# A change to a kernel

A Trainium2 kernel in raw Bass. Each change is traced through the code before it is run; then its result is given, and at the end why.

## The inputs

From the reference program:

~~~python
kernel_name = 'mk_decoder_postln_d1_seqx_r8_f940e2'
~~~

The reference program's inputs, by name, type and shape:

~~~text
x: float32 [16, 128, 256]
fside_S2_0: float32 [128]
ctx_2048: float32 [16, 128, 256]
L0_attn_wq: float32 [256, 256]
L0_attn_wk: float32 [256, 256]
L0_attn_wv: float32 [256, 256]
L0_attn_wo: float32 [256, 256]
L0_attn_fq1_w: float32 [16, 16]
L0_attn_fq1_b: float32 [16]
L0_attn_fq2_w: float32 [16, 16]
L0_attn_fq2_b: float32 [16]
L0_attn_fk1_w: float32 [16, 16]
L0_attn_fk1_b: float32 [16]
L0_attn_fk2_w: float32 [16, 16]
L0_attn_fk2_b: float32 [16]
L0_attn_norm_w: float32 [16]
L0_xattn_k: float32 [16, 256]
L0_ffn_gate_W_packed: int32 [2048, 128]
L0_ffn_gate_scales: float32 [2048, 8]
L0_ffn_up_W_packed: int32 [2048, 128]
L0_ffn_up_scales: float32 [2048, 8]
L0_ffn_down_W_packed: int32 [256, 1024]
L0_ffn_down_scales: float32 [256, 64]
~~~

## The kernel

This version passes the check below. Parts that the changes do not touch are left out, as marked.

~~~python
import concourse.bass as bass
from concourse import mybir
from contextlib import ExitStack
F32 = mybir.dt.float32
F32R = mybir.dt.float32r
I32 = mybir.dt.int32
ALU = mybir.AluOpType
ACT = mybir.ActivationFunctionType
AX = mybir.AxisListType
P = 128
B, S, D = 16, 128, 256
H, DK = 16, 16
NB = 4
G = B // NB
T = NB * S
KT = D // P
HT = 8
CH, CI = 16, 8
F = 2048
NT = F // P
QC = 256
NQ = F // QC
LN_EPS = 1e-5
RMS_EPS = 1e-5
def count(eng, sem, per_group, g, k):
    value = per_group * g + k
    if isinstance(value, int) and value <= 0:
        return
    eng.wait_ge(sem, value)
def decoder_layer(nc, x, xT, ctx, ctxT, wq, wk, wvT, woT, fT, bias, skip, toep,
# ... lines 31 to 36 left out
    with ExitStack() as stack:
        def sb(name, shape, dt=F32):
            return stack.enter_context(nc.sbuf_tensor(name, shape, dt))
        def sem(name):
            return stack.enter_context(nc.semaphore(name))
# ... lines 42 to 44 left out
        ffn_hi = sb("ffn_hi", [P, 3, 2, F], F32R)
        ffn_lo = sb("ffn_lo", [P, 3, 2, F], F32R)
        toep_sb = sb("toep_sb", [P, CH, 2 * P])
        ident = sb("ident", [P, P])
        causal = sb("causal", [P, P])
        head_one = sb("head_one", [P, HT, DK])
        head_mean = sb("head_mean", [P, P])
        skip_mat = sb("skip_mat", [P, CH, CI])
        head_sel = sb("head_sel", [P, HT])
        f_small = sb("f_small", [P, 4, DK])
        b_small = sb("b_small", [P, 6])
        skip_sb = sb("skip_sb", [P, 1])
        minus_half = sb("minus_half", [P, 1])
        act_bias = sb("act_bias", [P, 3])
        xT_sb = sb("xT_sb", [P, KT, T])
        x1T_sb = sb("x1T_sb", [P, KT, T])
        conv_sb = sb("conv_sb", [P, KT, NB, S])
        x_sb = sb("x_sb", [P, NB, D])
        ctxT_sb = sb("ctxT_sb", [P, KT, T])
        gate_q = sb("gate_q", [P, 2, T])
        o_sb = gate_q
        qT_sb = sb("qT_sb", [P, KT, T])
        ms_sb = qT_sb
        kT_sb = sb("kT_sb", [P, KT, T])
        prod_sb = kT_sb
        sc_sb = sb("sc_sb", [P, 2, 4, P])
        v_sb = sb("v_sb", [P, NB, HT, 3 * DK])
        ctx_sb = sb("ctx_sb", [P, NB, D])
        ve = sb("ve", [P, 3, NB])
        st = sb("st", [P, 3, NB, 6])
        mv = sb("mv", [P, 3, NB, 2])
        x2_sb = sb("x2_sb", [P, NB, D])
        qbd = sb("qbd", [P, 4, T])
        kv_sb = qbd[:, 0:2, :]
        z_sb = qbd[:, 2:4, :]
        psum = [stack.enter_context(nc.psum_tensor(f"bank{i}", [P, T], F32)) for i in range(8)]
        fb = psum[0:4]
        gate_ps, up_ps = psum[4], psum[5]
        down_ps = psum[6:8]
        def sems(*names):
            return [sem(n) for n in names]
        ld_fold, ld_wo, ld_toep, ld_small, ld_xT, ld_x, ld_ctxT, ld_ctx, stored = sems(
            "ld_fold", "ld_wo", "ld_toep", "ld_small", "ld_xT", "ld_x", "ld_ctxT", "ld_ctx", "stored")
        ld_w = sems("ld_w_even", "ld_w_odd")
        fold_mm, proj_mm, v_mm, s_mm, o_mm, ms_mm, wo_mm, x1T_mm = sems(
            "fold_mm", "proj_mm", "v_mm", "s_mm", "o_mm", "ms_mm", "wo_mm", "x1T_mm")
        y_mm, cT_mm, skip_mm, x2T_mm, gate_mm, up_mm, down_mm = sems(
            "y_mm", "cT_mm", "skip_mm", "x2T_mm", "gate_mm", "up_mm", "down_mm")
        fold_ready, q2_ready, v_ready, sq_ready, ms_ready, x1T_ready = sems(
            "fold_ready", "q2_ready", "v_ready", "sq_ready", "ms_ready", "x1T_ready")
        x2hi_ready, gelu_ready, ihi_ready, relu_ready, whi_ready = sems(
            "x2hi_ready", "gelu_ready", "ihi_ready", "relu_ready", "whi_ready")
        dve_const, bd_ready, qk_ready, qbd_ready, sm_ready, on_ready, z_ready, conv_ready = sems(
            "dve_const", "bd_ready", "qk_ready", "qbd_ready", "sm_ready", "on_ready", "z_ready", "conv_ready")
        half_ready, sk_ready, x2lo_ready, inter_ready = sems(
            "half_ready", "sk_ready", "x2lo_ready", "inter_ready")
        code_ready, sign_ready, scale_ready, sum4_ready, wlo_ready = sems(
            "code_ready", "sign_ready", "scale_ready", "sum4_ready", "wlo_ready")
        y_ready, st_ready, mv_ready, ve_ready, ln_ready = (
            sems(*[f"{n}{i}" for i in (1, 2, 3)]) for n in ("y_ready", "st_ready", "mv_ready", "ve_ready", "ln_ready"))
        x1_ready, x2_ready, res_ready = ln_ready
        filled, const_ready, pool_mask, rms_ready, kv_ready, prod_ready, ilo_ready, sum6_ready, deq_ready = sems(
# ... lines 107 to 109 left out
        with ExitStack() as early:
            def sbe(name, shape, dt=F32):
                return early.enter_context(nc.sbuf_tensor(name, shape, dt))
# ... lines 113 to 130 left out
        def channels(tile, kt, h):
            return tile[:, kt, :].rearrange("p (b c) -> p b c", c=S)[:, :, h * CI:(h + 1) * CI]
        def pairs(tile, i):
            return tile[:, i, :].rearrange("p (k b j i) -> p k b j i", k=KT, b=NB, i=CI)
        units = [(m, c) for m in range(3) for c in range(NQ)]
        NU = 2 * len(units)
        UPS = -(-NU // NT)
        packed = [(gate_p, gate_s), (up_p, up_s), (down_p, down_s)]
        slots = [[] for _ in range(NT)]
        slots[0] = [("proj", 0), ("proj", 1)]
        slots[1] = [("proj", 2), ("proj", 3), ("qbd", 0)]
        slots[2] = [("vproj", 0), ("proj", 4), ("proj", 5)]
        slots[3] = [("vproj", 1), ("proj", 6), ("proj", 7)]
        scores = [("score", u) for u in range(16)]
        slots[4] = scores[0:4] + [("qbd", 1)]
        slots[5] = scores[4:8] + [("qbd", 2)]
        slots[6] = scores[8:12] + [("qbd", 3)]
        slots[7] = scores[12:16] + [("score", 16), ("rms", 0)]
        slots[8] = [("rms", 1), ("outproj", 0), ("outproj", 1)]
        slots[9] = [("x1T", 0)]
        slots[10] = [("conv", h) for h in range(0, 3)]
        slots[11] = [("conv", h) for h in range(3, 6)]
        slots[12] = [("conv", h) for h in range(6, 9)]
        slots[13] = [("conv", h) for h in range(9, 12)]
        slots[14] = [("conv", h) for h in range(12, 15)]
        slots[15] = [("conv", 15)]
        def run(stages, g, slot):
            for name, k in slots[slot]:
                if name in stages:
                    stages[name](g, k)
        def schedule(eng, front, finish, ffn, tail, unpack):
            for s in range(NT):
                for n in range(UPS * s, UPS * (s + 1)):
                    unpack(n)
                run(front, 0, s)
            for n in range(UPS * NT, NU + 2):
                unpack(n)
            finish(0)
            with eng.Fori(1, G) as g:
                for s in range(NT):
                    ffn(g - 1, s)
                    run(front, g, s)
                tail(g - 1)
                finish(g)
            for s in range(NT):
                ffn(G - 1, s)
            tail(G - 1)
        block = stack.enter_context(nc.Block())
        @block.sync
        def _(sp):
            def load(g):
                tok, seq = (g * T, g * NB) if isinstance(g, int) else (sp.snap(g * T), sp.snap(g * NB))
                count(sp, proj_mm, 8, g, 0)
                sp.dma_start(xT_sb[:], xT_v[:, :, bass.ds(tok, T)]).then_inc(ld_xT, 16)
                if isinstance(g, int):
                    sp.wait_ge(fold_mm, 4)
                count(sp, z_ready, 16, g, 0)
                sp.dma_start(ctxT_sb[:], ctxT_v[:, :, bass.ds(tok, T)]).then_inc(ld_ctxT, 16)
                count(sp, x2_ready, NB, g, 0)
                sp.dma_start(x_sb[:], x_v[:, bass.ds(seq, NB), :]).then_inc(ld_x, 16)
                sp.dma_start(ctx_sb[:], ctx_v[:, bass.ds(seq, NB), :]).then_inc(ld_ctx, 16)
            def store(g):
                at = sp.snap(g * NB) if not isinstance(g, int) else g * NB
                count(sp, res_ready, NB, g, NB)
                sp.dma_start(out_v[:, bass.ds(at, NB), :], x2_sb[:]).then_inc(stored, 16)
            sp.dma_start(f_small[:], fT.rearrange("n p e -> p n e")).then_inc(ld_small, 16)
            sp.dma_start(b_small[:, 0:5], bias).then_inc(ld_small, 16)
            sp.dma_start(skip_sb[:], skip).then_inc(ld_small, 16)
            sp.dma_start(raw_wq, wq.rearrange("(k p) n -> p k n", p=P)).then_inc(ld_fold, 16)
            sp.dma_start(raw_wk, wk.rearrange("(k p) n -> p k n", p=P)).then_inc(ld_fold, 16)
            sp.dma_start(wv_sb[:], wvT.rearrange("(k p) n -> p k n", p=P)).then_inc(ld_wo, 16)
            sp.dma_start(wo_sb[:], woT.rearrange("(k p) n -> p k n", p=P)).then_inc(ld_wo, 16)
            load(0)
            sp.dma_start(toep_sb[:], toep.rearrange("h p n -> p h n")).then_inc(ld_toep, 16)
            with sp.Fori(1, G) as g:
                load(g)
                store(g - 1)
            store(G - 1)
            sp.wait_ge(stored, 16 * G)
        @block.gpsimd
        def _(pool):
            def fetch(u):
                m, c = units[u]
                codes, scales = packed[m]
                pool.dma_start(raw_w[:, u % 2, :], codes[:, c * QC:(c + 1) * QC]).then_inc(ld_w[u % 2], 16)
                src = scales[:, c * QC:(c + 1) * QC].unsqueeze(1).broadcast_to([HT, P // HT, QC])
                pool.dma_start(raw_s[:, u % 2, :], src).then_inc(ld_w[u % 2], 16)
            fetch(0)
            fetch(1)
            nc.gpsimd.memset(ident[:], 0.0).then_inc(filled, 1)
            nc.gpsimd.memset(causal[:], 1.0).then_inc(filled, 1)
            nc.gpsimd.memset(head_one[:], 1.0).then_inc(filled, 1)
            nc.gpsimd.memset(skip_mat[:], 1.0).then_inc(filled, 1)
            nc.gpsimd.memset(minus_half[:], -0.5).then_inc(filled, 1)
            nc.gpsimd.memset(v_sb[:], 0.0).then_inc(filled, 1)
            nc.gpsimd.memset(act_bias[:, 0:1], RMS_EPS).then_inc(filled, 1)
            nc.gpsimd.memset(act_bias[:, 1:2], -0.5).then_inc(filled, 1)
            nc.gpsimd.memset(act_bias[:, 2:3], -1.5).then_inc(filled, 1)
            pool.wait_ge(filled, 9)
            masks = ((head_one, HT, DK), (skip_mat, CH, CI))
            for tile, n, w in masks:
                nc.gpsimd.affine_select(out=tile[:], in_=tile[:], compare_op=ALU.is_ge, fill=0.0, base=0,
                                        pattern=[[-w, n], [0, w]], channel_multiplier=1).then_inc(pool_mask, 1)
            pool.wait_ge(pool_mask, 2)
            for tile, n, w in masks:
                nc.gpsimd.affine_select(out=tile[:], in_=tile[:], compare_op=ALU.is_ge, fill=0.0, base=w - 1,
# ... lines 237 to 239 left out
            nc.gpsimd.affine_select(out=causal[:], in_=causal[:], compare_op=ALU.is_ge, fill=0.0,
                                    base=0, pattern=[[1, P]], channel_multiplier=-1).then_inc(const_ready, 1)
            def unpack(step):
                n = step - 1
                if n < 0 or n >= NU:
                    return
                pool.wait_ge(relu_ready, 2 * n + 2)
                pool.wait_ge(sum4_ready, n + 1)
                nc.gpsimd.tensor_tensor(relu6[:, n % 2], relu4[:, n % 2], relu6[:, n % 2], ALU.subtract)\
                    .then_inc(sum6_ready, 1)
                pool.wait_ge(sum6_ready, n + 1)
                pool.wait_ge(scale_ready, n + 1)
                if n >= 2:
                    pool.wait_ge(whi_ready, n - 1)
                    pool.wait_ge(wlo_ready, n - 1)
                nc.gpsimd.tensor_tensor(weight[:, n % 2], relu6[:, n % 2], sgn_scale[:, n % 2], ALU.mult)\
                    .then_inc(deq_ready, 1)
                if n % 2 and n // 2 + 2 < len(units):
                    fetch(n // 2 + 2)
            def rms(g, mt):
                count(pool, ms_ready, 2, g, mt + 1)
                nc.gpsimd.tensor_tensor(ms_sb[:, mt, :], ms_sb[:, mt, :], minus_half[:].broadcast_to([P, T]),
                                        ALU.pow).then_inc(rms_ready, 1)
            def rstd(g, ln):
                count(pool, ve_ready[ln], 2, g, 2)
                nc.gpsimd.tensor_tensor(ve[:, ln, :], ve[:, ln, :], minus_half[:].broadcast_to([P, NB]),
                                        ALU.pow).then_inc(rstd_ready[ln], 1)
            def outproj(g, j):
                if j == 1:
                    rstd(g, 0)
            def x1T(g, _):
                count(pool, x1_ready, NB, g, NB)
                count(pool, ld_ctx, 16, g, 16)
                count(pool, s_mm, 16, g, 16)
                nc.gpsimd.tensor_tensor(prod_sb[:].rearrange("p k t -> p (k t)"),
                                        x_sb[:].rearrange("p b f -> p (b f)"),
                                        ctx_sb[:].rearrange("p b f -> p (b f)"), ALU.mult).then_inc(prod_ready, 1)
            def conv(g, h):
                if h == 0:
                    count(pool, ld_ctxT, 16, g, 16)
                    count(pool, x1T_ready, 2, g, 2)
                    count(pool, s_mm, 16, g, 16)
                if h >= 2:
                    count(pool, y_mm, 16, g, h - 1)
                for kt in range(KT):
                    v_i = channels(x1T_sb, kt, h).unsqueeze(2).broadcast_to([P, NB, CI, CI])
                    c_j = channels(ctxT_sb, kt, h).unsqueeze(3).broadcast_to([P, NB, CI, CI])
                    nc.gpsimd.tensor_tensor(pairs(kv_sb, h % 2)[:, kt], v_i, c_j, ALU.mult).then_inc(kv_ready, 1)
            def finish(g):
                rstd(g, 1)
            def ffn(g, n):
                count(pool, ihi_ready, NT, g, n + 1)
                if n >= 2:
                    count(pool, down_mm, NT, g, n - 1)
                nc.gpsimd.tensor_tensor(inter_lo[:, n % 2, :], inter[:], inter_hi[:, n % 2, :].bitcast(F32),
                                        ALU.subtract).then_inc(ilo_ready, 1)
            def tail(g):
                rstd(g, 2)
            schedule(pool, {"rms": rms, "outproj": outproj, "x1T": x1T, "conv": conv}, finish, ffn, tail, unpack)
        @block.scalar
        def _(act):
            for i in range(4):
                act.wait_ge(fold_mm, i + 1)
                nc.scalar.activation(fold_w[:, i].rearrange("p k n -> p (k n)"), fb[i][:, :], ACT.Copy)\
                    .then_inc(fold_ready, 1)
            act.wait_ge(filled, 9)
            act.wait_ge(bd_ready, 1)
            def unpack(n):
                if n < NU:
                    act.wait_ge(code_ready, n + 1)
                    if n >= 2:
                        act.wait_ge(sum6_ready, n - 1)
                    nc.scalar.activation(relu4[:, n % 2], code[:, n % 2], ACT.Relu, bias=act_bias[:, 1:2],
                                         scale=0.125)\
                        .then_inc(relu_ready, 1)
                    if n >= 2:
                        act.wait_ge(deq_ready, n - 1)
                    nc.scalar.activation(relu6[:, n % 2], code[:, n % 2], ACT.Relu, bias=act_bias[:, 2:3],
                                         scale=0.25).then_inc(relu_ready, 1)
                if 1 <= n <= NU:
                    act.wait_ge(deq_ready, n)
                    (m, c), w = units[(n - 1) // 2], (n - 1) % 2
                    nc.scalar.activation(ffn_hi[:, m, w, c * QC:(c + 1) * QC], weight[:, (n - 1) % 2], ACT.Copy)\
                        .then_inc(whi_ready, 1)
            def proj(g, p):
                if p % 2:
                    return
                is_q = p % 4 == 0
                count(act, proj_mm, 8, g, p + 1)
                count(act, qk_ready, 4, g, p // 2 - 1)
                if p < 4:
                    count(act, wo_mm, 2, g, 0)
                nc.scalar.activation(gate_q[:, (p // 2) % 2, :], fb[0][:, :], ACT.Identity,
                                     scale=DK ** -0.5 if is_q else 1.0,
                                     bias=b_small[:, 5:6] if is_q else b_small[:, 3:4]).then_inc(q2_ready, 1)
            def vproj(g, j):
                count(act, v_mm, 2, g, j + 1)
                count(act, o_mm, 16, g, 0)
                nc.scalar.activation(
                    v_sb[:, 2 * j:2 * j + 2].rearrange("p b t (w e) -> p (b t) w e", e=DK)[:, :, 0:3:2, :],
                    fb[2 + j][:, :].rearrange("p (n w e) -> p n w e", w=2, e=DK), ACT.Copy).then_inc(v_ready, 1)
            def rms(g, mt):
                count(act, o_mm, 16, g, 8 * mt + 8)
                count(act, qbd_ready, 4, g, 4)
                nc.scalar.activation(ms_sb[:, mt, :], fb[2 + mt][:, :], ACT.Square).then_inc(sq_ready, 1)
                count(act, ms_mm, 2, g, mt + 1)
                nc.scalar.activation(ms_sb[:, mt, :], fb[mt][:, :], ACT.Identity, bias=act_bias[:, 0:1])\
                    .then_inc(ms_ready, 1)
            def x1T(g, _):
                for j in range(KT):
                    count(act, x1T_mm, 2, g, j + 1)
                    nc.scalar.activation(x1T_sb[:, j, :], fb[2 + j][:, :], ACT.Copy).then_inc(x1T_ready, 1)
            def finish(g):
                if isinstance(g, int):
                    act.wait_ge(wlo_ready, NU)
                count(act, up_mm, NT, g, 0)
                for w in range(2):
                    count(act, x2T_mm, 2, g, w + 1)
                    nc.scalar.activation(x2T_hi[:, w, :], fb[w][:, :], ACT.Copy).then_inc(x2hi_ready, 1)
            def ffn(g, n):
                count(act, gate_mm, NT, g, n + 1)
                count(act, ilo_ready, NT, g, n)
                nc.scalar.activation(inter[:], gate_ps[:, :], ACT.Gelu_apprx_tanh).then_inc(gelu_ready, 1)
                count(act, inter_ready, NT, g, n + 1)
                if n >= 2:
                    count(act, down_mm, NT, g, n - 1)
                nc.scalar.activation(inter_hi[:, n % 2, :], inter[:], ACT.Copy).then_inc(ihi_ready, 1)
            schedule(act, {"proj": proj, "vproj": vproj, "rms": rms, "x1T": x1T}, finish, ffn, lambda g: None, unpack)
        @block.vector
        def _(dve):
            dve.wait_ge(ld_small, 48)
            dve.wait_ge(const_ready, 4)
            for i in range(4):
                nc.vector.tensor_tensor(f_bd[:, i, :].rearrange("p (h e) -> p h e", e=DK), head_one[:],
                                        f_small[:, i, :].unsqueeze(1).broadcast_to([P, HT, DK]), ALU.mult)\
                    .then_inc(dve_const, 1)
            nc.vector.tensor_scalar(head_mean[:], head_one[:].rearrange("p h e -> p (h e)"), 1.0 / DK, None,
                                    ALU.mult).then_inc(dve_const, 1)
            nc.vector.tensor_copy(head_sel[:], head_one[:, :, 0]).then_inc(dve_const, 1)
            nc.vector.tensor_scalar(skip_mat[:], skip_mat[:], skip_sb[:, 0:1], None, ALU.mult).then_inc(dve_const, 1)
            nc.vector.tensor_scalar(b_small[:, 5:6], b_small[:, 1:2], DK ** -0.5, None, ALU.mult).then_inc(bd_ready, 1)
            dve.wait_ge(ld_wo, 32)
            nc.vector.tensor_scalar(wo_sb[:], wo_sb[:], b_small[:, 4:5], None, ALU.mult).then_inc(dve_const, 1)
            dve.wait_ge(dve_const, 8)
            def unpack(n):
                if n < NU:
                    u, w = n // 2, n % 2
                    dve.wait_ge(ld_w[u % 2], 32 * (u // 2 + 1))
                    if n >= 2:
                        dve.wait_ge(relu_ready, 2 * n - 2)
                        dve.wait_ge(deq_ready, n - 1)
                    nc.vector.tensor_scalar(code[:, n % 2], raw_w[:, u % 2], 4 * w, 7, ALU.logical_shift_right,
                                            ALU.bitwise_and).then_inc(code_ready, 1)
                    if n:
                        dve.wait_ge(scale_ready, n)
                    nc.vector.tensor_scalar(sign[:], raw_w[:, u % 2], 4 * w, 8, ALU.logical_shift_right,
                                            ALU.bitwise_and).then_inc(sign_ready, 1)
                    dve.wait_ge(sign_ready, n + 1)
                    nc.vector.scalar_tensor_tensor(sgn_scale[:, n % 2], sign[:], 4.0, raw_s[:, u % 2],
                                                   ALU.subtract, ALU.mult).then_inc(scale_ready, 1)
                if 1 <= n <= NU:
                    q = n - 1
                    dve.wait_ge(relu_ready, 2 * q + 1)
                    nc.vector.scalar_tensor_tensor(relu4[:, q % 2], code[:, q % 2], -0.125, relu4[:, q % 2],
                                                   ALU.mult, ALU.subtract).then_inc(sum4_ready, 1)
                if n >= 2:
                    q = n - 2
                    (m, c), w = units[q // 2], q % 2
                    dve.wait_ge(whi_ready, q + 1)
                    nc.vector.tensor_tensor(ffn_lo[:, m, w, c * QC:(c + 1) * QC], weight[:, q % 2],
                                            ffn_hi[:, m, w, c * QC:(c + 1) * QC].bitcast(F32), ALU.subtract)\
                        .then_inc(wlo_ready, 1)
            def proj(g, p):
# ... lines 413 to 421 left out
                nc.vector.scalar_tensor_tensor((qT_sb if is_q else kT_sb)[:, mt, :], fb[1][:, :],
                                               b_small[:, 0:1] if is_q else b_small[:, 2:3],
                                               gate_q[:, (p // 2) % 2, :], ALU.add, ALU.mult).then_inc(qk_ready, 1)
            def spread(g, u):
                mt, hc = u // 2, u % 2
                count(dve, qk_ready, 4, g, 2 * mt + 1)
                count(dve, s_mm, 16, g, 4 * u)
                count(dve, y_mm, 16, g, 0)
                count(dve, conv_ready, 16, g, 0)
                for k in range(4):
                    h = 4 * hc + k
                    last = nc.vector.tensor_scalar(qbd[:, k, :], qT_sb[:, mt, :], head_sel[:, h:h + 1], None, ALU.mult)
                last.then_inc(qbd_ready, 1)
            def score(g, u):
                if u == 16:
                    return
                count(dve, s_mm, 16, g, u + 1)
                count(dve, o_mm, 16, g, u - 1)
                nc.vector.tensor_tensor(sc_sb[:, u % 2], fb[u % 2][:, :].rearrange("p (h c) -> p h c", c=P),
                                        causal[:].unsqueeze(1).broadcast_to([P, 4, P]), ALU.mult).then_inc(sm_ready, 1)
            def rms(g, mt):
                count(dve, rms_ready, 2, g, mt + 1)
                count(dve, qk_ready, 4, g, 4)
                count(dve, ms_mm, 2, g, mt + 1)
                nc.vector.tensor_tensor(o_sb[:, mt, :], fb[2 + mt][:, :], ms_sb[:, mt, :], ALU.mult)\
                    .then_inc(on_ready, 1)
            def stats(g, ln, tile, j):
                for b in (2 * j, 2 * j + 1):
                    if b == 0:
                        count(dve, ln_ready[ln], NB, g, 0)
                    if b == 2:
                        count(dve, st_ready[ln], NB, g, 2)
                    nc.vector.bn_stats(st[:, ln, b, :], tile[:, b, :]).then_inc(st_ready[ln], 1)
                if j == 0:
                    return
                for b in (0, 1):
                    nc.vector.bn_aggr(mv[:, ln, b, :], st[:, ln, b, :]).then_inc(mv_ready[ln], 1)
                count(dve, st_ready[ln], NB, g, 4)
                count(dve, mv_ready[ln], NB, g, 2)
                nc.vector.tensor_scalar(ve[:, ln, 0:2], mv[:, ln, 0:2, 1], LN_EPS, None, ALU.add).then_inc(ve_ready[ln], 1)
                for b in (2, 3):
                    nc.vector.bn_aggr(mv[:, ln, b, :], st[:, ln, b, :]).then_inc(mv_ready[ln], 1)
            def normalise(g, ln, tile, into):
                count(dve, mv_ready[ln], NB, g, NB)
                nc.vector.tensor_scalar(ve[:, ln, 2:4], mv[:, ln, 2:4, 1], LN_EPS, None, ALU.add).then_inc(ve_ready[ln], 1)
                count(dve, rstd_ready[ln], 1, g, 1)
                for b in range(NB):
                    nc.vector.tensor_scalar(into[:, b, :], tile[:, b, :], mv[:, ln, b, 0:1], ve[:, ln, b:b + 1],
                                            ALU.subtract, ALU.mult).then_inc(ln_ready[ln], 1)
            def outproj(g, j):
                count(dve, wo_mm, 2, g, j + 1)
                count(dve, ld_x, 16, g, 16)
                both = x_sb[:, 2 * j:2 * j + 2].rearrange("p b f -> p (b f)")
                nc.vector.tensor_tensor(both, fb[j][:, :], both, ALU.add).then_inc(y_ready[0], 1)
                count(dve, y_ready[0], 2, g, j + 1)
                stats(g, 0, x_sb, j)
                if j == 1:
                    normalise(g, 0, x_sb, x_sb)
# ... lines 480 to 493 left out
            def finish(g):
# ... lines 495 to 508 left out
                for w in range(2):
                    count(dve, x2hi_ready, 2, g, w + 1)
                    nc.vector.tensor_tensor(x2T_lo[:, w, :], fb[w][:, :], x2T_hi[:, w, :].bitcast(F32), ALU.subtract)\
                        .then_inc(x2lo_ready, 1)
            def ffn(g, n):
                count(dve, up_mm, NT, g, n + 1)
                count(dve, gelu_ready, NT, g, n + 1)
                nc.vector.tensor_tensor(inter[:], up_ps[:, :], inter[:], ALU.mult).then_inc(inter_ready, 1)
            def tail(g):
                count(dve, down_mm, NT, g, NT)
                for j in range(2):
                    both = x2_sb[:, 2 * j:2 * j + 2].rearrange("p b f -> p (b f)")
                    nc.vector.tensor_tensor(both, down_ps[j][:, :], both, ALU.add).then_inc(y_ready[2], 1)
                    count(dve, y_ready[2], 2, g, j + 1)
                    stats(g, 2, x2_sb, j)
                normalise(g, 2, x2_sb, x2_sb)
            schedule(dve, {"proj": proj, "qbd": spread, "score": score, "rms": rms, "outproj": outproj, "conv": conv},
                     finish, ffn, tail, unpack)
        @block.tensor
        def _(pe):
            pe.wait_ge(ld_fold, 32)
            pe.wait_ge(dve_const, 8)
            for i in range(4):
                raw = raw_wq if i < 2 else raw_wk
                for kt in range(KT):
                    for mt in range(KT):
                        at = kt * D + mt * P
                        last = nc.tensor.matmul(fb[i][:, at:at + P], raw[:, mt, kt * P:(kt + 1) * P], f_bd[:, i, :],
                                                start=True, stop=True)
                last.then_inc(fold_mm, 1)
            pe.wait_ge(ld_wo, 32)
            def proj(g, p):
                mt, is_k, first = p // 4, p % 4 // 2, p % 2
                if p == 0:
                    count(pe, ld_xT, 16, g, 16)
                    count(pe, x2lo_ready, 2, g, 0)
                    if isinstance(g, int):
                        pe.wait_ge(fold_ready, 4)
                if first:
                    count(pe, qk_ready, 4, g, p // 2)
# ... lines 549 to 555 left out
            def vproj(g, j):
                if j == 0:
                    count(pe, half_ready, 2, g, 0)
                for b in (2 * j, 2 * j + 1):
                    for kt in range(KT):
                        last = nc.tensor.matmul(fb[2 + j][:, (b % 2) * D:(b % 2 + 1) * D],
                                                xT_sb[:, kt, b * S:(b + 1) * S], wv_sb[:, kt, :],
                                                start=kt == 0, stop=kt == KT - 1)
                last.then_inc(v_mm, 1)
            def score(g, u):
                if u < 16:
# ... lines 567 to 572 left out
                    nc.tensor.matmul(fb[u % 2][:, :].rearrange("p (h c) -> p h c", c=P),
                                     kT_sb[:, mt, b * S:(b + 1) * S], qbd[:, :, b * S:(b + 1) * S],
                                     start=True, stop=True).then_inc(s_mm, 1)
                if u >= 1:
                    u -= 1
# ... lines 578 to 580 left out
                    for k in range(4):
                        pair, odd = (4 * hc + k) // 2, k % 2
                        last = nc.tensor.matmul(fb[2 + mt][32 * pair:32 * pair + 32, b * S:(b + 1) * S],
                                                v_sb[:, b, 4 * mt + pair, DK * odd:DK * odd + 2 * DK],
                                                sc_sb[:, u % 2, k, :], start=odd == 0, stop=odd == 1)
                    last.then_inc(o_mm, 1)
            def rms(g, mt):
                count(pe, sm_ready, 16, g, 16)
                count(pe, sq_ready, 2, g, mt + 1)
                nc.tensor.matmul(fb[mt][:, :], head_mean[:], ms_sb[:, mt, :], start=True, stop=True).then_inc(ms_mm, 1)
            def outproj(g, j):
                count(pe, on_ready, 2, g, 2)
                count(pe, ms_ready, 2, g, 2)
                for b in (2 * j, 2 * j + 1):
                    for kt in range(KT):
                        last = nc.tensor.matmul(fb[j][:, (b % 2) * D:(b % 2 + 1) * D],
                                                o_sb[:, kt, b * S:(b + 1) * S], wo_sb[:, kt, :],
                                                start=kt == 0, stop=kt == KT - 1)
                last.then_inc(wo_mm, 1)
            def x1T(g, _):
                count(pe, x1_ready, NB, g, NB)
                for j in range(KT):
                    for b in range(NB):
                        last = nc.tensor.transpose(fb[2 + j][:, b * S:(b + 1) * S], x_sb[:, b, j * P:(j + 1) * P],
                                                   ident[:])
                    last.then_inc(x1T_mm, 1)
            def conv(g, h):
                if h == 0 and isinstance(g, int):
                    pe.wait_ge(ld_toep, 16)
                count(pe, kv_ready, 32, g, 2 * h + 2)
                if h >= 2:
                    count(pe, z_ready, 16, g, h - 1)
                n = NB * CI * CI
                diag, off = toep_sb[:, h, 0:P], toep_sb[:, h, P:2 * P]
                kv = kv_sb[:, h % 2, :]
                nc.tensor.matmul(fb[h % 2][:, 0:n], diag, kv[:, 0:n], start=True, stop=True)
                nc.tensor.matmul(fb[h % 2][:, n:2 * n], off, kv[:, 0:n], start=True, stop=False)
                nc.tensor.matmul(fb[h % 2][:, n:2 * n], diag, kv[:, n:2 * n], start=False, stop=True).then_inc(y_mm, 1)
            def finish(g):
                count(pe, prod_ready, 1, g, 1)
                for j in range(2):
                    count(pe, z_ready, 16, g, 16)
                    nc.tensor.matmul(fb[j][:, :], skip_mat[:].rearrange("p h i -> p (h i)"), prod_sb[:, j, :],
                                     start=True, stop=True).then_inc(skip_mm, 1)
                count(pe, conv_ready, 16, g, 16)
                for j in range(2):
                    for b in (2 * j, 2 * j + 1):
                        for lt in range(KT):
                            at = (b % 2) * D + lt * P
                            last = nc.tensor.transpose(fb[2 + j][:, at:at + P], conv_sb[:, lt, b, :], ident[:])
                    last.then_inc(cT_mm, 1)
                count(pe, x2_ready, NB, g, NB)
                for w in range(2):
                    for b in range(NB):
                        last = nc.tensor.transpose(fb[w][:, b * S:(b + 1) * S], x2_sb[:, b, w::2], ident[:])
                    last.then_inc(x2T_mm, 1)
            def split_mm(ps, w_hi, w_lo, x_hi, x_lo, start, stop):
                nc.tensor.matmul(ps, w_hi, x_lo, start=start, stop=False, skip_group_check=True)
                nc.tensor.matmul(ps, w_lo, x_hi, start=False, stop=False, skip_group_check=True)
                return nc.tensor.matmul(ps, w_hi, x_hi, start=False, stop=stop, skip_group_check=True)
            def down(g, n):
                count(pe, ihi_ready, NT, g, n + 1)
                count(pe, ilo_ready, NT, g, n + 1)
                if n == 0:
                    count(pe, y_ready[2], 2, g, 0)
                cols = slice(n // 2 * D, (n // 2 + 1) * D)
                for b in range(NB):
                    toks = slice(b * S, (b + 1) * S)
                    last = split_mm(down_ps[b // 2][:, (b % 2) * D:(b % 2 + 1) * D],
                                    inter_hi[:, n % 2, toks], inter_lo[:, n % 2, toks],
                                    ffn_hi[:, 2, n % 2, cols], ffn_lo[:, 2, n % 2, cols],
                                    n == 0 and b % 2 == 0, n == NT - 1)
                last.then_inc(down_mm, 1)
            def ffn(g, n):
                if n == 0:
                    count(pe, x2hi_ready, 2, g, 2)
                    count(pe, x2lo_ready, 2, g, 2)
                cols = slice(n * P, (n + 1) * P)
                for m, ps, free, done in ((0, gate_ps, gelu_ready, gate_mm), (1, up_ps, inter_ready, up_mm)):
                    count(pe, free, NT, g, n)
                    for w in range(2):
                        last = split_mm(ps[:, :], ffn_hi[:, m, w, cols], ffn_lo[:, m, w, cols],
                                        x2T_hi[:, w, :], x2T_lo[:, w, :], w == 0, w == 1)
                    last.then_inc(done, 1)
                if n >= 1:
                    down(g, n - 1)
            def tail(g):
                down(g, NT - 1)
            schedule(pe, {"proj": proj, "vproj": vproj, "score": score, "rms": rms, "outproj": outproj, "x1T": x1T,
                          "conv": conv}, finish, ffn, tail, lambda n: None)
def kernel(**inputs):
    import numpy as np
    import concourse.bacc as bacc
    from concourse.bass_utils import run_bass_kernel_spmd
    a = {name.removeprefix("L0_"): np.asarray(v) for name, v in inputs.items()}
    heads = HT
    taps = a["xattn_k"]
    padded = np.concatenate([np.zeros((CH, P - 1), taps.dtype), taps], axis=1)
    toep = padded[:, P - 1 + np.arange(2 * P)[None, :] - np.arange(P)[:, None]]
    def by_input(packed):
        t = packed.reshape(NT // 2, P, 2, -1).transpose(3, 0, 2, 1)
        return t.reshape(t.shape[0], -1)
    def down_rows(packed):
        t = packed.T.reshape(NT // 2, -1, D).transpose(1, 0, 2)
        return t.reshape(t.shape[0], -1)
    arrays = {
        "x": a["x"],
        "xT": a["x"].transpose(2, 0, 1).reshape(D, B * S),
        "ctx": a["ctx_2048"],
        "ctxT": a["ctx_2048"].transpose(2, 0, 1).reshape(D, B * S),
        "wq": a["attn_wq"],
        "wk": a["attn_wk"],
        "wvT": a["attn_wv"].T,
        "woT": a["attn_wo"].T,
        "fT": np.stack([np.tile(a[f"attn_{n}_w"].T, (heads, 1)) for n in ("fq1", "fq2", "fk1", "fk2")]),
        "bias": np.stack([np.tile(a[n], heads) for n in ("attn_fq1_b", "attn_fq2_b", "attn_fk1_b", "attn_fk2_b",
                                                         "attn_norm_w")], axis=1),
        "skip": a["fside_S2_0"].reshape(P, 1),
        "toep": toep,
        "gate_p": by_input(a["ffn_gate_W_packed"]),
        "gate_s": by_input(a["ffn_gate_scales"]),
        "up_p": by_input(a["ffn_up_W_packed"]),
        "up_s": by_input(a["ffn_up_scales"]),
        "down_p": down_rows(a["ffn_down_W_packed"]),
        "down_s": down_rows(a["ffn_down_scales"]),
    }
    arrays = {n: np.ascontiguousarray(v) for n, v in arrays.items()}
    nc = bacc.Bacc("TRN2", target_bir_lowering=False, num_devices=1)
    aps = {n: nc.dram_tensor(f"in_{n}", v.shape, mybir.dt.from_np(v.dtype), kind="ExternalInput").ap()
           for n, v in arrays.items()}
    out = nc.dram_tensor("out_0", (B, S, D), F32, kind="ExternalOutput").ap()
    decoder_layer(nc, **aps, out=out)
    r = run_bass_kernel_spmd(nc, [{f"in_{n}": v for n, v in arrays.items()}], core_ids=[0])
    return r.results[0]["out_0"]
~~~

## The check

Each version is built for the chip and then run in the instruction-level simulator with its race detector on. The run must end, and the outputs must be finite and agree with the reference within bounds. A version can fail by a data race, a semaphore race, a deadlock, NaN or inf, wrong values, a read of memory that it has not written, or a refusal by the build. The simulator fills memory that was never written with NaN and refuses most reads of bytes that still belong to an earlier tile.

## Change 1, to the kernel above

~~~diff
--- before.py
+++ after.py
@@ -48,14 +48,13 @@
         ident = sb("ident", [P, P])
         causal = sb("causal", [P, P])
         head_one = sb("head_one", [P, HT, DK])
-        head_mean = sb("head_mean", [P, P])
         skip_mat = sb("skip_mat", [P, CH, CI])
         head_sel = sb("head_sel", [P, HT])
         f_small = sb("f_small", [P, 4, DK])
         b_small = sb("b_small", [P, 6])
         skip_sb = sb("skip_sb", [P, 1])
         minus_half = sb("minus_half", [P, 1])
-        act_bias = sb("act_bias", [P, 3])
+        act_bias = sb("act_bias", [P, 2])
         xT_sb = sb("xT_sb", [P, KT, T])
         x1T_sb = sb("x1T_sb", [P, KT, T])
         conv_sb = sb("conv_sb", [P, KT, NB, S])
@@ -64,12 +63,13 @@
         gate_q = sb("gate_q", [P, 2, T])
         o_sb = gate_q
         qT_sb = sb("qT_sb", [P, KT, T])
-        ms_sb = qT_sb
+        rms_sb = qT_sb
         kT_sb = sb("kT_sb", [P, KT, T])
-        prod_sb = kT_sb
+        fac_sb = prod_sb = kT_sb
         sc_sb = sb("sc_sb", [P, 2, 4, P])
         v_sb = sb("v_sb", [P, NB, HT, 3 * DK])
         ctx_sb = sb("ctx_sb", [P, NB, D])
+        inv_rms = sb("inv_rms", [P, NB * H])
         ve = sb("ve", [P, 3, NB])
         st = sb("st", [P, 3, NB, 6])
         mv = sb("mv", [P, 3, NB, 2])
@@ -86,18 +86,18 @@
         ld_fold, ld_wo, ld_toep, ld_small, ld_xT, ld_x, ld_ctxT, ld_ctx, stored = sems(
             "ld_fold", "ld_wo", "ld_toep", "ld_small", "ld_xT", "ld_x", "ld_ctxT", "ld_ctx", "stored")
         ld_w = sems("ld_w_even", "ld_w_odd")
-        fold_mm, proj_mm, v_mm, s_mm, o_mm, ms_mm, wo_mm, x1T_mm = sems(
-            "fold_mm", "proj_mm", "v_mm", "s_mm", "o_mm", "ms_mm", "wo_mm", "x1T_mm")
+        fold_mm, proj_mm, v_mm, s_mm, o_mm, ms_mm, rT_mm, wo_mm, x1T_mm = sems(
+            "fold_mm", "proj_mm", "v_mm", "s_mm", "o_mm", "ms_mm", "rT_mm", "wo_mm", "x1T_mm")
         y_mm, cT_mm, skip_mm, x2T_mm, gate_mm, up_mm, down_mm = sems(
             "y_mm", "cT_mm", "skip_mm", "x2T_mm", "gate_mm", "up_mm", "down_mm")
-        fold_ready, q2_ready, v_ready, sq_ready, ms_ready, x1T_ready = sems(
-            "fold_ready", "q2_ready", "v_ready", "sq_ready", "ms_ready", "x1T_ready")
+        fold_ready, q2_ready, v_ready, sq_ready, wide_ready, rT_ready, x1T_ready = sems(
+            "fold_ready", "q2_ready", "v_ready", "sq_ready", "wide_ready", "rT_ready", "x1T_ready")
         x2hi_ready, gelu_ready, ihi_ready, relu_ready, whi_ready = sems(
             "x2hi_ready", "gelu_ready", "ihi_ready", "relu_ready", "whi_ready")
         dve_const, bd_ready, qk_ready, qbd_ready, sm_ready, on_ready, z_ready, conv_ready = sems(
             "dve_const", "bd_ready", "qk_ready", "qbd_ready", "sm_ready", "on_ready", "z_ready", "conv_ready")
-        half_ready, sk_ready, x2lo_ready, inter_ready = sems(
-            "half_ready", "sk_ready", "x2lo_ready", "inter_ready")
+        ms_ready, half_ready, sk_ready, x2lo_ready, inter_ready = sems(
+            "ms_ready", "half_ready", "sk_ready", "x2lo_ready", "inter_ready")
         code_ready, sign_ready, scale_ready, sum4_ready, wlo_ready = sems(
             "code_ready", "sign_ready", "scale_ready", "sum4_ready", "wlo_ready")
         y_ready, st_ready, mv_ready, ve_ready, ln_ready = (
@@ -145,15 +145,16 @@
         slots[4] = scores[0:4] + [("qbd", 1)]
         slots[5] = scores[4:8] + [("qbd", 2)]
         slots[6] = scores[8:12] + [("qbd", 3)]
-        slots[7] = scores[12:16] + [("score", 16), ("rms", 0)]
-        slots[8] = [("rms", 1), ("outproj", 0), ("outproj", 1)]
-        slots[9] = [("x1T", 0)]
-        slots[10] = [("conv", h) for h in range(0, 3)]
-        slots[11] = [("conv", h) for h in range(3, 6)]
-        slots[12] = [("conv", h) for h in range(6, 9)]
-        slots[13] = [("conv", h) for h in range(9, 12)]
-        slots[14] = [("conv", h) for h in range(12, 15)]
-        slots[15] = [("conv", 15)]
+        slots[6] += [("square", 0)]
+        slots[7] = scores[12:16] + [("score", 16), ("square", 1)]
+        slots[8] = [("rms", 0)]
+        slots[9] = [("outproj", 0), ("outproj", 1)]
+        slots[10] = [("x1T", 0)]
+        slots[11] = [("conv", h) for h in range(0, 4)]
+        slots[12] = [("conv", h) for h in range(4, 7)]
+        slots[13] = [("conv", h) for h in range(7, 10)]
+        slots[14] = [("conv", h) for h in range(10, 13)]
+        slots[15] = [("conv", h) for h in range(13, 16)]
         def run(stages, g, slot):
             for name, k in slots[slot]:
                 if name in stages:
@@ -223,10 +224,9 @@
             nc.gpsimd.memset(skip_mat[:], 1.0).then_inc(filled, 1)
             nc.gpsimd.memset(minus_half[:], -0.5).then_inc(filled, 1)
             nc.gpsimd.memset(v_sb[:], 0.0).then_inc(filled, 1)
-            nc.gpsimd.memset(act_bias[:, 0:1], RMS_EPS).then_inc(filled, 1)
-            nc.gpsimd.memset(act_bias[:, 1:2], -0.5).then_inc(filled, 1)
-            nc.gpsimd.memset(act_bias[:, 2:3], -1.5).then_inc(filled, 1)
-            pool.wait_ge(filled, 9)
+            nc.gpsimd.memset(act_bias[:, 0:1], -0.5).then_inc(filled, 1)
+            nc.gpsimd.memset(act_bias[:, 1:2], -1.5).then_inc(filled, 1)
+            pool.wait_ge(filled, 8)
             masks = ((head_one, HT, DK), (skip_mat, CH, CI))
             for tile, n, w in masks:
                 nc.gpsimd.affine_select(out=tile[:], in_=tile[:], compare_op=ALU.is_ge, fill=0.0, base=0,
@@ -256,9 +256,9 @@
                     .then_inc(deq_ready, 1)
                 if n % 2 and n // 2 + 2 < len(units):
                     fetch(n // 2 + 2)
-            def rms(g, mt):
-                count(pool, ms_ready, 2, g, mt + 1)
-                nc.gpsimd.tensor_tensor(ms_sb[:, mt, :], ms_sb[:, mt, :], minus_half[:].broadcast_to([P, T]),
+            def rms(g, _):
+                count(pool, ms_ready, 1, g, 1)
+                nc.gpsimd.tensor_tensor(inv_rms[:], inv_rms[:], minus_half[:].broadcast_to([P, NB * H]),
                                         ALU.pow).then_inc(rms_ready, 1)
             def rstd(g, ln):
                 count(pool, ve_ready[ln], 2, g, 2)
@@ -302,19 +302,19 @@
                 act.wait_ge(fold_mm, i + 1)
                 nc.scalar.activation(fold_w[:, i].rearrange("p k n -> p (k n)"), fb[i][:, :], ACT.Copy)\
                     .then_inc(fold_ready, 1)
-            act.wait_ge(filled, 9)
+            act.wait_ge(filled, 8)
             act.wait_ge(bd_ready, 1)
             def unpack(n):
                 if n < NU:
                     act.wait_ge(code_ready, n + 1)
                     if n >= 2:
                         act.wait_ge(sum6_ready, n - 1)
-                    nc.scalar.activation(relu4[:, n % 2], code[:, n % 2], ACT.Relu, bias=act_bias[:, 1:2],
+                    nc.scalar.activation(relu4[:, n % 2], code[:, n % 2], ACT.Relu, bias=act_bias[:, 0:1],
                                          scale=0.125)\
                         .then_inc(relu_ready, 1)
                     if n >= 2:
                         act.wait_ge(deq_ready, n - 1)
-                    nc.scalar.activation(relu6[:, n % 2], code[:, n % 2], ACT.Relu, bias=act_bias[:, 2:3],
+                    nc.scalar.activation(relu6[:, n % 2], code[:, n % 2], ACT.Relu, bias=act_bias[:, 1:2],
                                          scale=0.25).then_inc(relu_ready, 1)
                 if 1 <= n <= NU:
                     act.wait_ge(deq_ready, n)
@@ -338,13 +338,19 @@
                 nc.scalar.activation(
                     v_sb[:, 2 * j:2 * j + 2].rearrange("p b t (w e) -> p (b t) w e", e=DK)[:, :, 0:3:2, :],
                     fb[2 + j][:, :].rearrange("p (n w e) -> p n w e", w=2, e=DK), ACT.Copy).then_inc(v_ready, 1)
-            def rms(g, mt):
+            def square(g, mt):
                 count(act, o_mm, 16, g, 8 * mt + 8)
-                count(act, qbd_ready, 4, g, 4)
-                nc.scalar.activation(ms_sb[:, mt, :], fb[2 + mt][:, :], ACT.Square).then_inc(sq_ready, 1)
-                count(act, ms_mm, 2, g, mt + 1)
-                nc.scalar.activation(ms_sb[:, mt, :], fb[mt][:, :], ACT.Identity, bias=act_bias[:, 0:1])\
-                    .then_inc(ms_ready, 1)
+                count(act, qbd_ready, 4, g, 2 * mt + 2)
+                nc.scalar.activation(rms_sb[:, mt, :], fb[2 + mt][:, :], ACT.Square).then_inc(sq_ready, 1)
+            def rms(g, _):
+                count(act, ms_mm, 2, g, 2)
+                count(act, rms_ready, 1, g, 1)
+                nc.scalar.activation(rms_sb[:].rearrange("p k (n e) -> p (k n) e", e=DK),
+                                     inv_rms[:].unsqueeze(2).broadcast_to([P, NB * H, DK]), ACT.Copy)\
+                    .then_inc(wide_ready, 1)
+                for mt in range(KT):
+                    count(act, rT_mm, 2, g, mt + 1)
+                    nc.scalar.activation(fac_sb[:, mt, :], fb[mt][:, :], ACT.Copy).then_inc(rT_ready, 1)
             def x1T(g, _):
                 for j in range(KT):
                     count(act, x1T_mm, 2, g, j + 1)
@@ -358,13 +364,14 @@
                     nc.scalar.activation(x2T_hi[:, w, :], fb[w][:, :], ACT.Copy).then_inc(x2hi_ready, 1)
             def ffn(g, n):
                 count(act, gate_mm, NT, g, n + 1)
-                count(act, ilo_ready, NT, g, n)
+                if n:
+                    count(act, ilo_ready, NT, g, n)
                 nc.scalar.activation(inter[:], gate_ps[:, :], ACT.Gelu_apprx_tanh).then_inc(gelu_ready, 1)
                 count(act, inter_ready, NT, g, n + 1)
                 if n >= 2:
                     count(act, down_mm, NT, g, n - 1)
                 nc.scalar.activation(inter_hi[:, n % 2, :], inter[:], ACT.Copy).then_inc(ihi_ready, 1)
-            schedule(act, {"proj": proj, "vproj": vproj, "rms": rms, "x1T": x1T}, finish, ffn, lambda g: None, unpack)
+            schedule(act, {"proj": proj, "vproj": vproj, "square": square, "rms": rms, "x1T": x1T}, finish, ffn, lambda g: None, unpack)
         @block.vector
         def _(dve):
             dve.wait_ge(ld_small, 48)
@@ -373,14 +380,12 @@
                 nc.vector.tensor_tensor(f_bd[:, i, :].rearrange("p (h e) -> p h e", e=DK), head_one[:],
                                         f_small[:, i, :].unsqueeze(1).broadcast_to([P, HT, DK]), ALU.mult)\
                     .then_inc(dve_const, 1)
-            nc.vector.tensor_scalar(head_mean[:], head_one[:].rearrange("p h e -> p (h e)"), 1.0 / DK, None,
-                                    ALU.mult).then_inc(dve_const, 1)
             nc.vector.tensor_copy(head_sel[:], head_one[:, :, 0]).then_inc(dve_const, 1)
             nc.vector.tensor_scalar(skip_mat[:], skip_mat[:], skip_sb[:, 0:1], None, ALU.mult).then_inc(dve_const, 1)
             nc.vector.tensor_scalar(b_small[:, 5:6], b_small[:, 1:2], DK ** -0.5, None, ALU.mult).then_inc(bd_ready, 1)
             dve.wait_ge(ld_wo, 32)
             nc.vector.tensor_scalar(wo_sb[:], wo_sb[:], b_small[:, 4:5], None, ALU.mult).then_inc(dve_const, 1)
-            dve.wait_ge(dve_const, 8)
+            dve.wait_ge(dve_const, 7)
             def unpack(n):
                 if n < NU:
                     u, w = n // 2, n % 2
@@ -439,15 +444,18 @@
                 count(dve, o_mm, 16, g, u - 1)
                 nc.vector.tensor_tensor(sc_sb[:, u % 2], fb[u % 2][:, :].rearrange("p (h c) -> p h c", c=P),
                                         causal[:].unsqueeze(1).broadcast_to([P, 4, P]), ALU.mult).then_inc(sm_ready, 1)
-            def rms(g, mt):
-                count(dve, rms_ready, 2, g, mt + 1)
+            def rms(g, _):
+                count(dve, ms_mm, 2, g, 2)
+                nc.vector.tensor_scalar(inv_rms[:], fb[0][:, 0:NB * H], 1.0 / DK, RMS_EPS, ALU.mult, ALU.add)\
+                    .then_inc(ms_ready, 1)
                 count(dve, qk_ready, 4, g, 4)
-                count(dve, ms_mm, 2, g, mt + 1)
-                nc.vector.tensor_tensor(o_sb[:, mt, :], fb[2 + mt][:, :], ms_sb[:, mt, :], ALU.mult)\
-                    .then_inc(on_ready, 1)
+                for mt in range(KT):
+                    count(dve, rT_ready, 2, g, mt + 1)
+                    nc.vector.tensor_tensor(o_sb[:, mt, :], fb[2 + mt][:, :], fac_sb[:, mt, :], ALU.mult)\
+                        .then_inc(on_ready, 1)
             def stats(g, ln, tile, j):
                 for b in (2 * j, 2 * j + 1):
-                    if b == 0:
+                    if b == 0 and ln < 2:
                         count(dve, ln_ready[ln], NB, g, 0)
                     if b == 2:
                         count(dve, st_ready[ln], NB, g, 2)
@@ -527,7 +535,7 @@
         @block.tensor
         def _(pe):
             pe.wait_ge(ld_fold, 32)
-            pe.wait_ge(dve_const, 8)
+            pe.wait_ge(dve_const, 7)
             for i in range(4):
                 raw = raw_wq if i < 2 else raw_wk
                 for kt in range(KT):
@@ -584,13 +592,24 @@
                                                 v_sb[:, b, 4 * mt + pair, DK * odd:DK * odd + 2 * DK],
                                                 sc_sb[:, u % 2, k, :], start=odd == 0, stop=odd == 1)
                     last.then_inc(o_mm, 1)
-            def rms(g, mt):
+            def square(g, mt):
                 count(pe, sm_ready, 16, g, 16)
                 count(pe, sq_ready, 2, g, mt + 1)
-                nc.tensor.matmul(fb[mt][:, :], head_mean[:], ms_sb[:, mt, :], start=True, stop=True).then_inc(ms_mm, 1)
+                for b in range(NB):
+                    at = b * H + mt * HT
+                    last = nc.tensor.matmul(fb[0][:, at:at + HT], rms_sb[:, mt, b * S:(b + 1) * S], head_sel[:],
+                                            start=True, stop=True)
+                last.then_inc(ms_mm, 1)
+            def rms(g, _):
+                count(pe, wide_ready, 1, g, 1)
+                wide = rms_sb[:].rearrange("p k t -> p (k t)")
+                for mt in range(KT):
+                    for b in range(NB):
+                        at = b * D + mt * P
+                        last = nc.tensor.transpose(fb[mt][:, b * S:(b + 1) * S], wide[:, at:at + P], ident[:])
+                    last.then_inc(rT_mm, 1)
             def outproj(g, j):
                 count(pe, on_ready, 2, g, 2)
-                count(pe, ms_ready, 2, g, 2)
                 for b in (2 * j, 2 * j + 1):
                     for kt in range(KT):
                         last = nc.tensor.matmul(fb[j][:, (b % 2) * D:(b % 2 + 1) * D],
@@ -641,8 +660,6 @@
             def down(g, n):
                 count(pe, ihi_ready, NT, g, n + 1)
                 count(pe, ilo_ready, NT, g, n + 1)
-                if n == 0:
-                    count(pe, y_ready[2], 2, g, 0)
                 cols = slice(n // 2 * D, (n // 2 + 1) * D)
                 for b in range(NB):
                     toks = slice(b * S, (b + 1) * S)
@@ -657,7 +674,8 @@
                     count(pe, x2lo_ready, 2, g, 2)
                 cols = slice(n * P, (n + 1) * P)
                 for m, ps, free, done in ((0, gate_ps, gelu_ready, gate_mm), (1, up_ps, inter_ready, up_mm)):
-                    count(pe, free, NT, g, n)
+                    if n:
+                        count(pe, free, NT, g, n)
                     for w in range(2):
                         last = split_mm(ps[:, :], ffn_hi[:, m, w, cols], ffn_lo[:, m, w, cols],
                                         x2T_hi[:, w, :], x2T_lo[:, w, :], w == 0, w == 1)
@@ -666,8 +684,8 @@
                     down(g, n - 1)
             def tail(g):
                 down(g, NT - 1)
-            schedule(pe, {"proj": proj, "vproj": vproj, "score": score, "rms": rms, "outproj": outproj, "x1T": x1T,
-                          "conv": conv}, finish, ffn, tail, lambda n: None)
+            schedule(pe, {"proj": proj, "vproj": vproj, "score": score, "square": square, "rms": rms,
+                          "outproj": outproj, "x1T": x1T, "conv": conv}, finish, ffn, tail, lambda n: None)
 def kernel(**inputs):
     import numpy as np
     import concourse.bacc as bacc
~~~

### Trace

1. The diff, hunk by hunk.
- SBUF: `head_mean` goes (512 B per partition), `act_bias` goes from 3 columns to 2, `ms_sb` becomes `rms_sb` (still `qT_sb`), `fac_sb` joins `prod_sb` on `kT_sb`, and `inv_rms` [128, 64] is new (256 B).
- Semaphores: `rT_mm`, `wide_ready` and `rT_ready` are new; `ms_ready` changes producer.
- Slots: ("square", 0) ends slot 6, ("square", 1) ends slot 7, one "rms" is in slot 8, and later stages shift.
- Pool: 8 fills, not 9; one `pow` on `inv_rms`.
- ACT: bias columns renumbered; `square`, a widening copy into `rms_sb`, and copies of banks 0 and 1 into `fac_sb`; the `ilo_ready` wait at n = 0 dropped.
- DVE: `dve_const` 7; `inv_rms` from bank 0; `o_sb` from banks 2, 3 and `fac_sb`; the LN 3 wait in `stats` dropped.
- PE: `square` matmuls into bank 0, `rms` transposes into banks 0 and 1; the waits on `ms_ready`, on `y_ready[2]` and on `free` at n = 0 dropped.

2. Constants. Fills left: ident, causal, head_one, skip_mat, minus_half, v_sb, two act_bias columns, which is 8, matching `pool.wait_ge(filled, 8)` and ACT's wait. `dve_const` gets 4 from `f_bd`, then head_sel, skip_mat and wo_sb, which is 7. Biases: -0.5 is now column 0 and -1.5 column 1, as the Relu lines read them. All agree. SBUF shrinks.

3. Shapes. `NB * H` = 64. `square` writes at `b * 16 + mt * 8`, 8 columns each, so 4 x 2 x 8 = 64 columns of bank 0, all covered. `rms_sb` viewed as [(k n), e] is 2 x 32 = 64 by 16, matching `inv_rms` broadcast. Transposes read `b * 256 + mt * 128`, up to 1024. `fac_sb` gets [128, 512] from one bank. Pool's `pow` touches SBUF only, and the PSUM reads are on DVE and ACT, which the Trainium skill allows.

4. ACT `square(0, 0)`: waits `o_mm` 8 and `qbd_ready` 2. Does anything still read `qT_sb[:, 0, :]`? Its readers in `spread` are u = 0 and 1 (`mt = u // 2`), and `qbd_ready` 2 covers both. For mt = 1 the wait is 4, covering u = 2 and 3. `o_mm` 8 comes after the matmuls for unit 7, issued by PE inside score(8), which is in slot 6. This wait can be met.

5. PE `square(0, 0)`. Its first line is `count(pe, sm_ready, 16, g, 16)`, so at g = 0 PE waits for `sm_ready` >= 16. Where does this stand in PE's stream? `slots[6] = scores[8:12] + [("qbd", 3)]`, then `slots[6] += [("square", 0)]`. PE has no "qbd" stage. So PE's order is score 8, 9, 10, 11, then square 0; score 12 to 15 and score 16 are in slot 7, behind it.

Question: can `sm_ready` reach 16 before PE passes that wait? The printed increment is in DVE's `score`: it waits `count(dve, s_mm, 16, g, u + 1)` and then ends `.then_inc(sm_ready, 1)`. `s_mm` is raised by PE once for each u < 16. Hand count at g = 0: slot 4 gives `s_mm` 4, slot 5 gives 8, slot 6 gives 12. DVE can do u = 0 to 11, waiting `s_mm` 1 to 12 and `o_mm` up to 10 for u = 11 (`u - 1`). PE in score(11) issues the o matmuls of unit 10, so `o_mm` reaches 11. DVE thus finishes unit 11 with `sm_ready` = 12.

Next, DVE's score(12) needs `s_mm` 13. That matmul is PE's score(12), which sits behind the wait for `sm_ready` 16. PE waits on DVE for 16, DVE holds at 12 and waits on PE for `s_mm` 13. Each engine has a single program counter and its own stream, by the Trainium skill's architecture page, so PE cannot step past a wait. Neither the SP, Pool nor ACT lines printed increment `sm_ready` or `s_mm`.

6. Could a left-out line help? The left-out lines of PE `score`, DVE `proj`, `conv` and `finish` are not visible. DVE's `conv` and `finish` come after slot 6 at g = 0, and its `proj` before it. For the printed counts to work (`sm_ready` 16 per group, 16 units, one increment each), no spare increments fit. The hidden lines of `score` on PE precede the printed matmuls and cannot issue score(12) early. The cycle stands.

7. Other engines at that point. DVE slot 6 runs score 8 to 11 and spread(3), whose wait is `s_mm` 12, met by PE's score(11). DVE `square` does not exist, so DVE goes to slot 7, finishes its unpack and stops at score(12). ACT does square(0), unpacks in slot 7 and stops at square(1) on `o_mm` 16. SP's loop iteration waits on later counts. The weight unpack depends on Pool, ACT and DVE only, so it advances until these stops and gives PE nothing.

8. Removed waits, briefly.
- ACT gelu(g, 0) overwrites `inter`, last read by Pool for n = 15 of g - 1. PE's tail `down` waited `ilo_ready` for n = 15 before the gate matmuls of g, and ACT waits `gate_mm`. Closed.
- PE at n = 0 reuses gate_ps and up_ps: tail waited `ihi_ready` 16 of g - 1, which follows `inter_ready`, which follows `gelu_ready`. Closed.
- `down(g, 0)` reuses banks 6 and 7: PE waited `x2lo_ready` 2g + 2, produced after DVE's tail(g - 1), which itself waits `y_ready[2]`. Closed.
- `stats` for LN 3: `st` was last read by bn_aggr, whose `mv_ready` was waited in `normalise`. `mv` was last read by the earlier normalise; DVE is strict FIFO by the Trainium skill, and ACT, PE and DVE waits of `finish` lie between. No failure seen, and none of this is reached in group 0.

9. The later half of the new RMS path. ACT's widening copy waits `ms_mm` 2 and `rms_ready` 1; DVE waits `ms_mm` 2 before reading bank 0; PE's transposes wait `wide_ready`, which follows DVE's read of bank 0 through `ms_ready` and Pool. `fac_sb` overwrites `kT_sb` after `rT_mm`, behind all score matmuls on PE. DVE multiplies after `rT_ready`, with bank 2 or 3 as its only PSUM input. Orders hold, but the code is not reached.

10. Weighing. The one fault is the `sm_ready` 16 wait placed by slot 6 ahead of score 12 to 15. It is met in group 0 on every schedule, before any other changed access that could go wrong: PE stops at `sm_ready` 12 of 16, and DVE at `s_mm` 12 of 13. The build has nothing evident to refuse. The forecast is a hang.

Verdict before the run: it deadlocks (chance of passing: 2 in 100).

### Result

The version deadlocked.

~~~text
DeadlockException: Deadlock detected!
simulate(): machine quiescent with 6 timeline(s) still parked — deadlock:
  Core 0: PE waits for DVE, DVE waits for PE.
  The program has branches, so an instruction said to be still to come may never run.
  Core 0: PE is stuck at I-3116 (EventSemaphore, just before kernel.py:600): sm_ready (Sem143) is 12 and must be >= 16. DVE I-1906 (TensorTensor, kernel.py:445) would add 1, but comes 1 instruction after I-1905, where DVE is stuck; 19 more instructions would add to it.
  Core 0: DVE is stuck at I-1905 (EventSemaphore, just before kernel.py:445): s_mm (Sem114) is 12 and must be >= 13. PE I-3125 (Matmult, kernel.py:581) would add 1, but comes 7 instructions after I-3116, where PE is stuck; 19 more instructions would add to it.
  Core 0: ACT is stuck at I-1051 (EventSemaphore, just before kernel.py:344): o_mm (Sem115) is 11 and must be >= 16. PE I-3131 (Matmult, kernel.py:591) would add 1, but comes 12 instructions after I-3116, where PE is stuck; 20 more instructions would add to it.
  Core 0: SP is stuck at I-81 (DMACopy, kernel.py:189): z_ready (Sem145) is 0 and must be >= 16. DVE I-2097 (TensorTensor, kernel.py:495) would add 1, but comes 106 instructions after I-1905, where DVE is stuck; 31 more instructions would add to it.
  Core 0: PL is stuck at I-336 (TensorTensor, kernel.py:248): sum4_ready (Sem155) is 23 and must be >= 24. DVE I-1925 (TensorScalarPtr, kernel.py:408) would add 1, but comes 12 instructions after I-1905, where DVE is stuck; 24 more instructions would add to it.
~~~

## Trying a fix

Step 5 found it: PE at I-3116 needs `sm_ready` 16 and has 12, and DVE at I-1905 needs `s_mm` 13. Lowering the count would let score 12 overwrite bank 0, so both groups of PE square matmuls must follow score 16; ACT may still square early.

~~~diff
--- before.py
+++ after.py
@@ -594,11 +594,14 @@
                     last.then_inc(o_mm, 1)
             def square(g, mt):
+                if mt == 0:
+                    return
                 count(pe, sm_ready, 16, g, 16)
-                count(pe, sq_ready, 2, g, mt + 1)
-                for b in range(NB):
-                    at = b * H + mt * HT
-                    last = nc.tensor.matmul(fb[0][:, at:at + HT], rms_sb[:, mt, b * S:(b + 1) * S], head_sel[:],
-                                            start=True, stop=True)
-                last.then_inc(ms_mm, 1)
+                for kt in range(KT):
+                    count(pe, sq_ready, 2, g, kt + 1)
+                    for b in range(NB):
+                        at = b * H + kt * HT
+                        last = nc.tensor.matmul(fb[0][:, at:at + HT], rms_sb[:, kt, b * S:(b + 1) * S], head_sel[:],
+                                                start=True, stop=True)
+                    last.then_inc(ms_mm, 1)
             def rms(g, _):
                 count(pe, wide_ready, 1, g, 1)
~~~

PE now passes slot 6 and issues scores 12 to 15 before it waits for `sm_ready` 16, so nothing waits in a circle. Both halves then enter bank 0 with no score left to overwrite them, and `ms_mm` still gains 2 per group. ACT keeps its early square of bank 2. The remaining risk is the RMS path and the dropped waits, which the hang hid; their orders appear closed, though some neighbouring lines are left out. Chance of passing: 85 in 100.

The patched version passed the check.

The run confirms that PE gets past slot 6 and that the RMS path and the dropped waits pass together, in the simulator and not on a chip; no hunk was tested alone. It cures the fault, giving up PE's early square 0 matmuls but not ACT's square. "must follow score 16" is too strong for the first group of square matmuls (`kt` = 0): `sm_ready` 16 needs only score 15, and bank 0's last score is 14.

## Why change 1 failed

The deciding rule comes from the code and the Trainium skill's architecture page: each engine runs its own instruction stream and meets others only through semaphores, so a count must be reachable from what stands ahead of the wait in its own stream and from what the other engines can do with that. Before the change `("rms", 0)` stood after `("score", 16)` in slot 7, behind all 16 score matmuls. A chip would hang too (not run).

The trace in hindsight. Step 5 decided it. Step 9 is false at "Orders hold": square(0) in slot 6 writes columns of `fb[0]` that score 12 and 14, full 512-column matmuls with `start=True`, rewrite before DVE reads them for `inv_rms`. Step 10 is therefore false at "The one fault": the hang hid a second (read from the code, not run). The patched version lacks both, as its square matmuls on PE come in slot 7 behind the scores. Step 6 leaned on left-out lines; the message puts the next increment of each count behind the other engine's stop. The patched version ran clean with the dropped waits of step 8, on the simulator only.

To carry over. When a wait is moved ahead of other work in its engine's stream, check that its count can be reached by the other engines without that work. When an access is moved too, check whether work now behind it overwrites its result before the result is read.
